# A change to a kernel

A Trainium2 kernel in raw Bass. Each change is traced through the code before it is run; then its result is given, and at the end why.

## The inputs

From the reference program:

~~~python
kernel_name = 'mk_seq_preln_d2_jaxref_r4_1acac3'
~~~

The reference program's inputs, by name, type and shape:

~~~text
L0_attn_x: float32 [4, 2048, 256]
L0_attn_ln1_w: float32 [256]
L0_attn_mu_r: float32 [256]
L0_attn_mu_k: float32 [256]
L0_attn_mu_v: float32 [256]
L0_attn_mu_w: float32 [256]
L0_attn_mu_g: float32 [256]
L0_attn_Wr: float32 [256, 256]
L0_attn_Wk: float32 [256, 256]
L0_attn_Wv: float32 [256, 256]
L0_attn_Wg: float32 [256, 256]
L0_attn_Wo: float32 [256, 256]
L0_attn_w0: float32 [256]
L0_attn_wA: float32 [256, 64]
L0_attn_wB: float32 [64, 256]
L0_attn_u: float32 [16, 16]
L0_attn_gn_w: float32 [16, 16]
L0_attn_gn_b: float32 [16, 16]
L0_attn_ln2_w: float32 [256]
L0_attn_ffn_w1: float32 [256, 1024]
L0_attn_ffn_w2: float32 [1024, 256]
L0_ffn_shared_up: float32 [2, 128, 256]
L0_ffn_shared_down: float32 [2, 256, 128]
L0_ffn_routed_up: float32 [16, 128, 256]
L0_ffn_routed_down: float32 [16, 256, 128]
L0_ffn_router_w: float32 [16, 256]
L1_attn_W_in: float32 [1024, 256]
L1_attn_W_conv: float32 [512, 1, 4]
L1_attn_b_conv: float32 [512]
L1_attn_W_x: float32 [32, 512]
L1_attn_W_dt: float32 [512, 512]
L1_attn_b_dt: float32 [512]
L1_attn_W_out: float32 [256, 512]
L1_attn_A_log: float32 [512, 16]
L1_attn_D: float32 [512]
L1_ffn_router_w0: float32 [256, 32]
L1_ffn_wg0: float32 [32, 256, 128]
L1_ffn_wu0: float32 [32, 256, 128]
L1_ffn_wd0: float32 [32, 128, 256]
L1_ffn_router_w1: float32 [256, 32]
L1_ffn_wg1: float32 [32, 256, 128]
L1_ffn_wu1: float32 [32, 256, 128]
L1_ffn_wd1: float32 [32, 128, 256]
~~~

## The kernel

This version passes the check below. Parts that the changes do not touch are left out, as marked.

~~~python
from contextlib import ExitStack
import concourse.bass as bass
from concourse import mybir
P = 128
ALU = mybir.AluOpType
ACT = mybir.ActivationFunctionType
F32 = mybir.dt.float32
EPS_LN = 1e-5
EPS_RMS = 1e-6
EPS_GN = 1e-5
LANE_STEP = 8192
A_COLS = ("mu_r", "mu_k", "mu_v", "mu_w", "mu_g", "ln1_w", "ln2_w", "w0", "u")
A_COLS_BY_VALUE = ("gn_w", "gn_b")
class Mark:
    def __init__(self, lane, ordinal, body):
        self.lane, self.ordinal, self.body = lane, ordinal, body
class Lane:
    def __init__(self, nc, engine, name, stack):
        self.engine = engine
        self.sem = stack.enter_context(nc.semaphore(name))
        self.pause = stack.enter_context(nc.semaphore(name + "_pause"))
        self.base, self.count, self.waited, self.body, self.last = 0, 0, {}, 0, None
    def begin(self, base, body):
        self.base, self.count, self.waited, self.body = base, 0, {}, body
    def mark(self, instruction):
        self.count += 1
        instruction.then_inc(self.sem, 1)
        self.last = Mark(self, self.count, self.body)
        return self.last
    def after(self, *marks):
        for m in marks:
            if m is None or m.body != self.body or self.waited.get(m.lane, 0) >= m.ordinal:
                continue
            self.waited[m.lane] = m.ordinal
            self.engine.wait_ge(m.lane.sem, m.lane.base + m.ordinal)
    def after_alone(self, *marks):
        self.after(*marks)
        self.engine.sem_inc(self.pause, 1)
    def finish(self):
        assert self.count < LANE_STEP
        if self.count:
            self.engine.wait_ge(self.sem, self.base + self.count)
        self.engine.sem_inc(self.sem, LANE_STEP - self.count)
class Lanes:
    def __init__(self, nc, phase, stack):
        self.pe = Lane(nc, nc.tensor, f"{phase}_pe", stack)
        self.act = Lane(nc, nc.scalar, f"{phase}_act", stack)
        self.dve = Lane(nc, nc.vector, f"{phase}_dve", stack)
        self.pool = Lane(nc, nc.gpsimd, f"{phase}_pool", stack)
        self.sp = Lane(nc, nc.sync, f"{phase}_sp", stack)
        self.all = [self.pe, self.act, self.dve, self.pool, self.sp]
        self.bodies = 0
    def begin(self, index):
        self.bodies += 1
        for lane in self.all:
            lane.begin(index * LANE_STEP + 1, self.bodies)
        for lane in self.all:
            for other in self.all:
                if other is not lane:
                    lane.engine.wait_ge(other.sem, other.base)
        self.sp.engine.sem_inc(self.sp.pause, 1)
    def prime(self):
        for lane in self.all:
            lane.engine.sem_inc(lane.sem, 1)
    def finish(self):
        for lane in self.all:
            lane.finish()
    def so_far(self):
        return [lane.last for lane in self.all if lane.last is not None]
class Banks:
    def __init__(self, tensor, first, count):
        self.tensor, self.first, self.count, self.turn = tensor, first, count, 0
        self.freed = [None] * count
    def begin(self):
        self.turn, self.freed = 0, [None] * self.count
    def take(self, lane):
        i = self.turn % self.count
        self.turn += 1
        assert self.freed[i] != "held"
        lane.after(self.freed[i])
        self.freed[i] = "held"
        return i, self.tensor[:, self.first + i, :]
    def claim(self, lane):
        while all(f == "held" for f in self.freed):
            yield
        while self.freed[self.turn % self.count] == "held":
            self.turn += 1
        return self.take(lane)
class Shared:
    def __init__(self, tensor):
        self.tensor, self.readers = tensor, []
    def claim(self, *lanes):
        for lane in lanes:
            lane.after(*self.readers)
        self.readers = []
class Background:
    def __init__(self, *streams):
        self.streams = [[rate, 0.0, list(stages)] for rate, stages in streams]
    def pull(self):
        for stream in self.streams:
            stream[1] += stream[0]
            while stream[1] >= 1 and stream[2]:
                stream[1] -= 1
                self.advance(stream[2])
            stream[1] = min(stream[1], 1.0)
    @staticmethod
    def advance(stages):
        try:
            next(stages[0])
        except StopIteration:
            stages.pop(0)
    def advance_all(self):
        for _, _, stages in self.streams:
            if stages:
                self.advance(stages)
    def drain(self, until=lambda: False):
        while any(stages for _, _, stages in self.streams) and not until():
            self.advance_all()
def abreast(*stages):
    stages = list(stages)
    while stages:
        for stage in list(stages):
            try:
                next(stage)
            except StopIteration:
                stages.remove(stage)
            yield
def load(nc, sem, pairs):
    for dst, src in pairs:
        nc.sync.dma_start(dst, src).then_inc(sem, 16)
    return 16 * len(pairs)
class Columns:
    sent = 0
def matmuls(nc, out, pairs):
    for n, (lhsT, rhs) in enumerate(pairs):
        Columns.sent += 2 * max(P, out.shape[1])
        last = nc.tensor.matmul(out, lhsT, rhs, start=(n == 0), stop=(n == len(pairs) - 1))
    return last
def layer0_phase(nc, psum, consts, I, L, sems, x_in, x_out, second_layer):
    C, D, H, DK, LORA, F = 512, 256, 16, 16, 64, 1024
    E, SH, TOP = 16, 2, 4
    KB, TL, HP, FB = D // P, C // P, P // DK, F // P
    NCH = x_in.shape[0] * x_in.shape[1] // C
    HALF = C // 2
    with ExitStack() as st, ExitStack() as scanning:
        sb = lambda name, shape, dt=F32: st.enter_context(nc.sbuf_tensor("a_" + name, shape, dt))
        brief = lambda name, shape, dt=F32: scanning.enter_context(nc.sbuf_tensor("a_" + name, shape, dt, side="right"))
        sem = lambda name: sems.enter_context(nc.semaphore("a_" + name))
        pe, act, dve, pool, sp = L.pe, L.act, L.dve, L.pool, L.sp
        s_load, s_mid, s_late, s_xa, s_vout, s_gout = sem("load"), sem("mid"), sem("late"), sem("xa"), sem("vout"), sem("gout")
        s_xb, s_store = ([sem(f"{n}{i}") for i in range(2)] for n in ("xb", "store"))
        W = {n: brief(n, [P, KB, D]) for n in ("Wr", "Wk", "Wv", "Wg")}
        W["Wo"] = sb("Wo", [P, KB, D])
        wA, wB = brief("wA", [P, KB, LORA]), brief("wB", [LORA, D])
        w1, w2 = sb("w1", [P, KB, F]), sb("w2", [P, FB, D])
        W_up, W_down = sb("W_up", [P, SH + E, KB, P]), sb("W_down", [P, SH + E, D])
        W_router = sb("W_router", [P, KB, E])
        same_head, of_head, to_value = sb("same_head", [P, P]), sb("of_head", [P, P]), sb("to_value", [P, DK // 4, 32])
        centre = sb("centre", [P, P])
        chunk_mask = sb("chunk_mask", [P, NCH + 1])
        names = A_COLS + A_COLS_BY_VALUE
        col_pack = sb("cols", [P, len(names), KB])
        cols = {n: col_pack[:, i, :] for i, n in enumerate(names)}
        ident, neghalf = consts["ident"], consts["neghalf"]
        rk = [brief(f"rk{i}", [P, 2, KB, C]) for i in range(2)]
        rv = [brief("rv0", [P, KB, C]), sb("rv1", [P, KB, C])]
        decay = [brief(f"decay{i}", [P, KB, C + 1]) for i in range(2)]
        gate = [brief("gate0", [P, KB, C]), sb("gate1", [P, KB, C])]
        NV, NS, NP = 6, 4, 6
        kv, S, prod = brief("kv", [P, NV, C + 1]), brief("S", [P, NS, C + 1]), brief("prod", [P, NP, C])
        v_rows = nc.dram_tensor("v_rows", (2, D, C), F32).ap()
        s_vrep = [sem(f"vrep{i}") for i in range(NV)]
        carry = sb("carry", [P, KB * DK])
        o, sq = sb("o", [P, KB, C]), sb("sq", [P, C])
        xa = sb("xa", [P, TL, D])
        x1 = xa
        xb = [sb(f"xb{i}", [P, TL, D]) for i in range(2)]
        ha, hb_ = brief("ha", [P, TL, D]), sb("hb", [P, TL, D])
        hT, xx = brief("hT", [P, KB, C + 1]), ha[:, :, :].rearrange("p t d -> p (t d)").rearrange("p (k c) -> p k c", k=KB)
        xm = [brief(f"xm{i}", [P, KB, C]) for i in range(2)]
        xT = [sb(f"xT{i}", [P, KB, C]) for i in range(2)]
        NHE, NHF, NG = 4, 2, 3
        hid_e, hid_f = sb("hid_e", [P, NHE, C]), sb("hid_f", [P, NHF, C])
        lora = sb("lora", [LORA, C])
        gates, gT = sb("gates", [P, TL, E]), lora[0:E, :]
        g_rows = nc.dram_tensor("g_rows", (2, E, C), F32).ap()
        g_rep, s_grep = sb("g_rep", [P, NG, C]), [sem(f"grep{i}") for i in range(NG)]
        small = lambda n: [sb(f"{n}{i}", [P, TL]) for i in range(3)]
        stats, mv = ([sb(f"{n}{i}", [P, TL, w]) for i in range(3)] for n, w in (("stats", 6), ("mv", 2)))
        rstd, shift, ms = small("rstd"), small("shift"), small("ms")
        ln_rstd, ln_shift = small("ln_rstd"), small("ln_shift")
        roots = sb("roots", [P, 2 * TL])
        ssq, eps_gn, eps_rms = sb("ssq", [P, TL]), consts["eps"], sb("eps_rms", [P, 1])
        R = {n: sb("router_" + n, w) for n, w in (("peak", [P, TL]), ("total", [P, TL]), ("prob", [P, TL, E]), ("best", [P, TL, 8]), ("chosen", [P, TL, E]))}
        L.prime()
        chunks_in = x_in.rearrange("b (c t p) d -> p (b c) t d", p=P, t=TL)
        nc.sync.dma_start(xa[:, :, :], chunks_in[:, 0, :, :]).then_inc(s_xa, 16)
        loaded_first = load(nc, s_load, [(ident[:, :], I["ident"]), (col_pack[:, :, :], I["a_cols"]), (chunk_mask[:, :], I["chunk_mask"])])
        loaded_mid = load(nc, s_mid, [(wA[:, :, :], I["a_wA"]), (wB[:, :], I["L0_attn_wB"])] + [(W[n][:, :, :], I["a_" + n]) for n in ("Wk", "Wr", "Wv", "Wg")] +
                          [(of_head[:, :], I["of_head"]), (to_value[:, :, :], I["to_value"]), (same_head[:, :], I["same_head"])])
        loaded_late = load(nc, s_late, [(W["Wo"][:, :, :], I["a_Wo"]), (w1[:, :, :], I["a_w1"]), (w2[:, :, :], I["a_w2"]),
                                        (W_up[:, :, :, :], I["b_up"]), (W_down[:, :, :], I["b_down"]), (W_router[:, :, :], I["b_router"])])
        L.begin(0)
        dve.mark(nc.vector.memset(neghalf[:, :], -0.5))
        dve.mark(nc.vector.memset(eps_gn[:, :], EPS_GN))
        m_set = dve.mark(nc.vector.memset(eps_rms[:, :], EPS_RMS))
        assert EPS_GN == EPS_LN
        dve.mark(nc.vector.memset(carry[:, :], 0.0))
        dve.mark(nc.vector.memset(hT[:, :, C], 0.0))
        dve.mark(nc.vector.memset(kv[:, :, 0], 0.0))
        for i in range(2):
            m_first = dve.mark(nc.vector.memset(decay[i][:, :, 0], 1.0))
        dve.engine.wait_ge(s_load, loaded_first)
        dve.after(m_first)
        dve.mark(nc.vector.tensor_scalar(col_pack[:, len(A_COLS):, :], col_pack[:, len(A_COLS):, :], 0.5, None, ALU.mult))
        for lane in (act, pool):
            lane.after(m_set)
        for lane in (act, pe):
            lane.engine.wait_ge(s_load, loaded_first)
        chunk_of = lambda view, c: view[:, c, :, :]
        chunks_out = x_out.rearrange("(c t p) d -> p c t d", p=P, t=TL)
        OB, EB, FD, G = 0, Banks(psum, 2, 2), Banks(psum, 4, 1), Banks(psum, 5, 3)
        flat = lambda ap: ap.rearrange("p a b -> p (a b)")
        m_done, in_small, now, ends = {}, [], [0], []
        def is_done(*names):
            return all(n in m_done for n in names)
        def rest(steps):
            until = now[0] + steps
            for _ in range(3 * steps):
                if now[0] >= until:
                    break
                yield
# ... lines 233 to 248 left out
        def log_root(v, square, eps, m):
            nc.scalar.preload_act_table_set("natural_log_exp_and_others")
            act.after(m)
            m = act.mark(nc.scalar.activation(v[:, :], square, ACT.Ln, bias=eps[:, 0:1]))
            act.after(m)
            return act.mark(nc.scalar.activation(v[:, :], v[:, :], ACT.Exp, scale=-0.5))
        def shifted(i, scale, m):
            dve.after(m)
            return dve.mark(nc.vector.scalar_tensor_tensor(out=shift[i][:, :], in0=mv[i][:, :, 0], scalar=-1.0, in1=scale, op0=ALU.mult, op1=ALU.mult))
        def scaled(dst, src, scale, bias):
            for t in range(TL):
                if t == TL // 2:
                    yield
                if bias is None:
                    m = act.mark(nc.scalar.activation(dst[:, t, :], src[:, t, :], ACT.Copy, scale=scale[:, t:t + 1]))
                else:
                    m = act.mark(nc.scalar.activation(dst[:, t, :], src[:, t, :], ACT.Identity, scale=scale[:, t:t + 1], bias=bias[:, t:t + 1]))
            return m
        def transposed(src, dst, m_src, scale=None):
            marks = []
            for kb in range(KB):
                i, bank = yield from G.claim(pe)
                pe.after(m_src)
                for t in range(TL):
                    m = nc.tensor.transpose(bank[:, t * P:(t + 1) * P], src[:, t, kb * P:(kb + 1) * P], ident[:, :])
                Columns.sent += TL * P
                m = pe.mark(m)
                yield
# ... lines 277 to 284 left out
        def load_xa(c):
            sp.after(m_done.get(("xa free", c - 1)), *(m_done["x1 free", c - 3] if c >= 3 else []))
            nc.sync.dma_start(xa[:, :, :], chunk_of(chunks_in, c)).then_inc(s_xa, 16)
        def load_xb(c):
            slot = c % 2
            if c >= 2:
                sp.engine.wait_ge(s_store[slot], 16 * (c // 2))
            nc.sync.dma_start(xb[slot][:, :, :], chunk_of(chunks_in, c)).then_inc(s_xb[slot], 16)
        def before(c):
# ... lines 294 to 311 left out
            act.after(m_halo)
            marks = yield from transposed(ha, lambda kb: hT[:, kb, 1:C + 1], m, lambda kb: cols["ln1_w"][:, kb:kb + 1])
            yield
            m_xx = []
            for kb in range(KB):
                dve.after(*marks)
                m_xx.append(dve.mark(nc.vector.tensor_tensor(xx[:, kb, :], hT[:, kb, 0:C], hT[:, kb, 1:C + 1], ALU.subtract)))
            xm_free = [m_done.get(("xm free", c - 1, i)) for i in range(2)]
            def mixed(n, mu):
                buf = xm[n % 2]
                dve.after(xm_free[n % 2])
                for kb in range(KB):
                    dve.after(m_xx[kb])
                    m = dve.mark(nc.vector.scalar_tensor_tensor(out=buf[:, kb, :], in0=xx[:, kb, :], scalar=cols[mu][:, kb:kb + 1],
                                                                in1=hT[:, kb, 1:C + 1], op0=ALU.mult, op1=ALU.add))
                return buf, m
            def project(n, mu, w, dst, free):
                buf, m_x = mixed(n, mu)
                yield
                for ob in range(KB):
                    i, bank = yield from G.claim(pe)
                    pe.after(m_x)
                    m = xm_free[n % 2] = pe.mark(matmuls(nc, bank, [(w[:, kb, ob * P:(ob + 1) * P], buf[:, kb, :]) for kb in range(KB)]))
                    yield
                    act.after(m, *free)
                    m = G.freed[i] = act.mark(nc.scalar.copy(dst[:, ob, :], bank))
                return m
            while c >= 2 and not is_done(("scanned", c - 2)):
                yield
            scanned = m_done.get(("scanned", c - 2), [])
            buf, m = mixed(0, "mu_w")
            yield
            while in_small:
                yield
            in_small.append("lora")
            i, bank = yield from G.claim(pe)
            if c == 0:
                pe.engine.wait_ge(s_mid, loaded_mid)
                dve.engine.wait_ge(s_mid, loaded_mid)
                m_done["centre"] = dve.mark(nc.vector.tensor_tensor(centre[:, :], ident[:, :], same_head[:, :], ALU.subtract))
            pe.after(m)
            m = xm_free[0] = pe.mark(matmuls(nc, bank[0:LORA, :], [(wA[:, kb, :], buf[:, kb, :]) for kb in range(KB)]))
            yield
            act.after(m)
            if m_done.get("stored gates", 0):
                act.engine.wait_ge(s_gout, 16 * m_done["stored gates"])
            m_lora = G.freed[i] = act.mark(nc.scalar.activation(lora[:, :], bank[0:LORA, :], ACT.Tanh))
            yield
            products = []
            for ob in range(KB):
                i, bank = yield from G.claim(pe)
                pe.after(m_lora)
                m = m_done["lora free"] = pe.mark(matmuls(nc, bank, [(wB[:, ob * P:(ob + 1) * P], lora[:, :])]))
                products.append((i, bank, m))
            yield
            for ob, (i, bank, m) in enumerate(products):
                act.after(m, *scanned)
                m = G.freed[i] = act.mark(nc.scalar.activation(decay[slot][:, ob, 1:C + 1], bank, ACT.Exp, bias=cols["w0"][:, ob:ob + 1]))
                act.after(m)
                m_decay = act.mark(nc.scalar.activation(decay[slot][:, ob, 1:C + 1], decay[slot][:, ob, 1:C + 1], ACT.Exp, scale=-1.0))
            in_small.clear()
            yield
            m_k = yield from project(1, "mu_k", W["Wk"], kT, scanned)
            m_r = yield from project(2, "mu_r", W["Wr"], rT, scanned)
            yield from rest(2)
            ruk = xm[1]
            dve.after(m_r, m_k, xm_free[1])
            for kb in range(KB):
                m_ruk = dve.mark(nc.vector.scalar_tensor_tensor(out=ruk[:, kb, :], in0=rT[:, kb, :], scalar=cols["u"][:, kb:kb + 1],
                                                                in1=kT[:, kb, :], op0=ALU.mult, op1=ALU.mult))
            while c >= 2 and not is_done(("normed", c - 2, 1)):
                yield
            normed = [m_done.get(("normed", c - 2, kb)) for kb in range(KB)]
            xm_free[1] = m_ruk
            buf, m_x = mixed(4, "mu_v")
            yield
            for ob in range(KB):
                i, bank = yield from G.claim(pe)
                pe.after(m_x)
                m = xm_free[0] = pe.mark(matmuls(nc, bank, [(W["Wv"][:, kb, ob * P:(ob + 1) * P], buf[:, kb, :]) for kb in range(KB)]))
                yield
                act.after(m, *normed)
                m_v = G.freed[i] = act.mark(nc.scalar.copy(vT[:, ob, :], bank))
            yield
            sp.after(m_v)
            nc.sync.dma_start(v_rows[slot].rearrange("(k p) t -> p k t", p=P), vT[:, :, :]).then_inc(s_vout, 16)
            m_done["stored", c] = True
            if c == 0:
                m_done["ready", c] = [m_k, m_r, m_decay]
            buf, m_x = mixed(6, "mu_g")
            m_done["mixed", c] = m_x
            yield
            for ob in range(KB):
                i, bank = yield from G.claim(pe)
                pe.after(m_x)
                m = xm_free[0] = pe.mark(matmuls(nc, bank, [(W["Wg"][:, kb, ob * P:(ob + 1) * P], buf[:, kb, :]) for kb in range(KB)]))
                yield
                act.after(m, *normed)
                m = act.mark(nc.scalar.activation(gate[slot][:, ob, :], bank, ACT.Tanh, scale=0.5))
                yield from rest(1)
                dve.after(m)
                m = G.freed[i] = dve.mark(nc.vector.scalar_tensor_tensor(out=gate[slot][:, ob, :], in0=gate[slot][:, ob, :], scalar=1.0, in1=bank,
                                                                         op0=ALU.add, op1=ALU.mult))
                m_done["gate", c, ob] = m
            for kb in range(KB):
                i, bank = yield from G.claim(pe)
                pe.after(m_ruk)
                m = xm_free[1] = pe.mark(matmuls(nc, bank, [(of_head[:, :], ruk[:, kb, :])]))
                yield from rest(1)
                dve.after(m, m_v)
# ... lines 422 to 424 left out
            for i in range(2):
                m_done["xm free", c, i] = xm_free[i]
            m_done["ready", c] = [m_k, m_r, m_decay]
        def head_norm(c, kb):
# ... lines 429 to 450 left out
            act.after(m)
            m = G.freed[i] = act.mark(nc.scalar.activation(sqk, bank, ACT.Ln, bias=eps_gn[:, 0:1]))
            act.after(m)
            m = act.mark(nc.scalar.activation(sqk, sqk, ACT.Exp, scale=-0.5))
            yield from rest(1)
            dve.after(m, m_even)
            m = m_done["o free bank", c, kb] = dve.mark(nc.vector.scalar_tensor_tensor(out=ok, in0=psum[:, OB + kb, :], scalar=cols["gn_w"][:, kb:kb + 1],
                                                                                       in1=sqk, op0=ALU.mult, op1=ALU.mult))
            dve.after(m, m_done["gate", c, kb])
            m = dve.mark(nc.vector.scalar_tensor_tensor(out=ok, in0=ok, scalar=cols["gn_b"][:, kb:kb + 1], in1=gate[slot][:, kb, :], op0=ALU.add, op1=ALU.mult))
            m_done["normed", c, kb] = m
        def attention_out(c):
# ... lines 463 to 470 left out
            yield from rest(1)
            products = []
            for half in range(2):
                i, bank = yield from G.claim(pe)
                pe.after(m_done["normed", c, 0], m_done["normed", c, 1])
                for t in range(2):
                    at = (2 * half + t) * P
                    m = matmuls(nc, bank[:, t * D:(t + 1) * D], [(o[:, kb, at:at + P], W["Wo"][:, kb, :]) for kb in range(KB)])
                products.append((i, bank, pe.mark(m)))
                if half == 1:
                    m_done["o free", c] = products[half][2]
                yield
            while c + 2 < NCH and not is_done(("xa free", c + 2)):
# ... lines 484 to 488 left out
            m_added = []
            for half, (i, bank, m) in enumerate(products):
                dve.after(m, m_x1)
                part = flat(x1[:, 2 * half:2 * half + 2, :])
                m = G.freed[i] = dve.mark(nc.vector.tensor_tensor(part, part, bank, ALU.add))
                m_added.append(m)
# ... lines 495 to 514 left out
            h2T = xT[slot]
            marks = yield from transposed(hb_, lambda kb: h2T[:, kb, :], m, lambda kb: cols["ln2_w"][:, kb:kb + 1])
            m_done["hb free", c] = marks[-1]
            m_done["h2T", c] = marks
        def feed_forward(c):
            slot = c % 2
            marks, h2T = m_done["h2T", c], xT[slot]
            hid = {}
            for half in range(2):
                for f in range(FB // 2 + 1):
                    if f < FB // 2:
                        i, bank = yield from G.claim(pe)
                        pe.after(*marks)
                        for s in range(2):
                            at = (2 * f + s) * P
                            m = matmuls(nc, bank[:, s * HALF:(s + 1) * HALF], [(w1[:, kb, at:at + P], h2T[:, kb, half * HALF:(half + 1) * HALF]) for kb in range(KB)])
                        m = pe.mark(m)
                        if half == 1 and f == FB // 2 - 1:
                            m_done["h2T free", c] = m
                    yield
# ... lines 535 to 538 left out
                    if f > 0:
                        r = (f - 1) % NHF
                        pe.after(hid[r])
                        for s in range(2):
                            for t in range(2):
                                first, final = f == 1 and s == 0 and t == 0, f == FB // 2 and s == 1 and t == 1
                                m_down = nc.tensor.matmul(sums[:, t * D:(t + 1) * D], hid_f[:, r, s * HALF + t * P:s * HALF + (t + 1) * P], w2[:, 2 * (f - 1) + s, :],
                                                          start=first, stop=final, skip_group_check=True)
                        Columns.sent += 8 * D
                        m_down = m_done["hid_f free", r] = pe.mark(m_down)
                    yield
                    if f < FB // 2:
                        r = f % NHF
                        act.after(m, m_done.get(("hid_f free", r)))
                        hid[r] = G.freed[i] = act.mark(nc.scalar.activation(hid_f[:, r, :], bank, ACT.Gelu))
                ends.append(feed_forward_out(c, half, j, sums, m_down))
        def feed_forward_out(c, half, j, sums, m_down):
            yield from rest(1)
            dve.after(m_down, m_done["summed x", c])
            part = flat(xb[c % 2][:, 2 * half:2 * half + 2, :])
            FD.freed[j] = m_done["mid", c, half] = dve.mark(nc.vector.tensor_tensor(part, part, sums, ALU.add))
        def expert_inputs(c):
            slot = c % 2
# ... lines 562 to 590 left out
            act.after(m)
            m = act.mark(nc.scalar.activation(prob[:, :, :], prob[:, :, :], ACT.Exp))
            yield from rest(1)
            dve.after(m, m_done.get(("gates free", c - 1)))
# ... lines 595 to 613 left out
            for t in range(TL):
                m = nc.tensor.transpose(bank[0:E, t * P:(t + 1) * P], gates[:, t, :], ident[:, :])
            m = m_done["gates free", c] = pe.mark(m)
            yield
            while in_small:
                yield
            act.after(m, m_done.get("lora free"))
            if c >= 1:
                act.engine.wait_ge(s_gout, 16 * c)
# ... lines 623 to 629 left out
            for k in range(NG):
                fetch_gate(c, k)
            m_done["gates", c] = True
        def fetch_gate(c, e):
            if e == 0:
                sp.engine.wait_ge(s_gout, 16 * c + 16)
            n = c * E + e
            sp.after(m_done.get(("gate used", n - NG)))
            nc.sync.dma_start(g_rep[:, n % NG, :], g_rows[c % 2, e:e + 1, :].rearrange("a t -> (a t)").partition_broadcast(P)).then_inc(s_grep[n % NG], 16)
        def experts(c):
# ... lines 640 to 644 left out
            NE = SH + E
            for e in range(NE + 3):
# ... lines 647 to 652 left out
                if q >= 0:
# ... lines 654 to 659 left out
                    for t in range(TL):
                        m_down = nc.tensor.matmul(banks[t // 2][1][:, (t % 2) * D:(t % 2 + 1) * D], hid_e[:, r, t * P:(t + 1) * P], W_down[:, q, :],
                                                  start=(q == 0 and t % 2 == 0), stop=(q == NE - 1 and t % 2 == 1), skip_group_check=True)
                    Columns.sent += 8 * D
                    m_down = m_done["hid_e free", r] = pe.mark(m_down)
                yield
# ... lines 666 to 683 left out
        def experts_out(c, banks, m_down):
            slot = c % 2
            xb_ = xb[slot]
            yield from rest(2)
            dve.after(m_down, m_done["read x", c])
            for half, (i, bank) in enumerate(banks):
                part = flat(xb_[:, 2 * half:2 * half + 2, :])
                m = EB.freed[i] = dve.mark(nc.vector.tensor_tensor(part, part, bank, ALU.add))
            yield
            sp.after(m)
            nc.sync.dma_start(chunk_of(chunks_out, c), xb_[:, :, :]).then_inc(s_store[slot], 16)
            m_done["out", c] = True
        def block_work(expert_chunk, ff_chunk):
            work = experts(expert_chunk) if expert_chunk is not None else iter(())
            more, fed = True, ff_chunk is None
            while more or not fed:
                if not fed and is_done(("h2T", ff_chunk)):
                    yield from feed_forward(ff_chunk)
                    fed = True
                if more:
                    more = next(work, "end") != "end"
                yield
        steps = KB * DK
        CHAIN_RATE, BEFORE_RATE, NORM_RATE, LEAD = 3, 1.3, 1.5, 3
        PACE = 4800
# ... lines 709 to 715 left out
            def fetch_channel(g, s, c):
                hb, v = divmod(s, DK)
                sp.after(m_scan.get(g - NV))
                at = hb * P + 32 * (v % 4) + 8 * (v // 4)
                rows = v_rows[c % 2, at:at + HP, :]
                nc.sync.dma_start(kv[:, g % NV, 1:C + 1], rows.unsqueeze(1).broadcast_to([HP, DK, C])).then_inc(s_vrep[g % NV], 16)
# ... lines 722 to 798 left out
        def stages(c):
            def prepare():
                main, chain, inputs, ahead = [], [], [], [first] if c == 0 else []
                if c >= 1:
                    main.append(block_work(c - 2 if c >= 2 else None, c - 1))
                    chain.append(attention_out(c - 1))
                    inputs.append(expert_inputs(c - 1))
                if c + 1 < NCH:
                    ahead.append(before(c + 1))
                return main, chain, inputs, ahead, [head_norm(c, 0)]
            return prepare
# ... lines 810 to 820 left out
        def wait_stored(engine, chunks=None):
            for slot in range(2):
                engine.wait_ge(s_store[slot], 16 * (NCH // 2 if chunks is None else len(range(slot, chunks, 2))))
# ... lines 824 to 826 left out
def layer1_phase(nc, psum, consts, I, L, sems, Z, route_of, x_in, x_out):
    C, D, E, N, KC = 512, 256, 512, 16, 4
    KB, EB, TL, NCH = D // P, E // P, C // P, x_in.shape[0] // C
    PER_SEQ = 4
    NE, GR, TOP, EX = Z.ne, Z.GROUPS, Z.TOP, Z.EXPERTS
    AX = mybir.AxisListType.X
    with ExitStack() as st, ExitStack() as early:
        sb = lambda name, shape, dt=F32: st.enter_context(nc.sbuf_tensor("c_" + name, shape, dt))
        soon = lambda name, shape, dt=F32: early.enter_context(nc.sbuf_tensor("c_" + name, shape, dt, side="right"))
        sem = lambda name: sems.enter_context(nc.semaphore("c_" + name))
        pe, act, dve, pool, sp = L.pe, L.act, L.dve, L.pool, L.sp
        s_load, s_rest, s_xa, s_xb, s_store, s_bout = (sem(n) for n in ("load", "rest", "xa", "xb", "store", "bout"))
# ... lines 839 to 844 left out
        W_B = soon("W_B", [P, EB, N])
        col_pack = soon("cols", [P, EB, N + KC + 3])
        A = col_pack[:, :, 0:N]
# ... lines 848 to 854 left out
        B = tmp[0:N, 1, :]
        norm[0] = small(soon, 0)
        NB = 4
        b_rows = nc.dram_tensor("b_rows", (2, N, C), F32).ap()
        s_brep = [sem(f"brep{i}") for i in range(N // NB)]
        s_sorted = [sem(f"sorted{i}") for i in range(2)]
        NR, NX, DA, ND = 8, 6, 3, 3
# ... lines 862 to 865 left out
        G, YB = Banks(psum, 0, 3), 6
        G.freed = [*bank_marks, "held"]
        per_chunk = 16 * TL * Z.picks
        m_done = {}
        def is_done(*names):
            return all(n in m_done for n in names)
        LAG, POOL_LAG, GAP, SIZES_FROM = 2, 5, 6, 38
        def pause(n):
            for _ in range(n):
                yield
        def normalise(src, dst, buf, m_src, m_free):
            stats, mv, rstd, shift = (buf[n] for n in ("stats", "mv", "rstd", "shift"))
            dve.after(*m_src)
# ... lines 879 to 916 left out
        def load_xa(c):
            sp.after(m_done.get(("xa free", c - 1)))
            nc.sync.dma_start(xa[:, :, :], chunk_of(chunks_in, c)).then_inc(s_xa, 16)
        def load_xb(c):
            if c >= 1:
                sp.engine.wait_ge(s_store, c * 16)
                sp.after(m_done["xb free", c - 1])
            nc.sync.dma_start(xb[:, :, :], chunk_of(chunks_in, c)).then_inc(s_xb, 16)
# ... lines 925 to 946 left out
        def prepare(c):
            dve.engine.wait_ge(s_xa, c * 16 + 16)
            m = yield from normalise(xa, xa, norm[0], (), ())
            yield
            marks = yield from transposed(xa, xT, KB, m, [m_done.get(("xT free", c - 1))])
            m_done["xa free", c] = marks[-1]
            if c + 1 < NCH:
                load_xa(c + 1)
            m_done["xT", c] = marks
# ... lines 956 to 1073 left out
        def staggered(stages, gap):
            running, k = [], 0
            while stages or running:
                if stages and k % gap == 0:
                    running.append(stages.pop(0))
                k += 1
                for stage in list(running):
                    if next(stage, "end") == "end":
                        running.remove(stage)
                yield
# ... lines 1084 to 1211 left out
        AFTER_RATE, MAIN_RATE, SORT_RATE, AHEAD = 1.2, 0.8, 0.4, 2
        def fetch_rows(c, k, m):
            if k == 0:
                sp.engine.wait_ge(s_bout, c * 16 + 16)
            sp.after(m)
            nc.sync.dma_start(Brep[:, k * NB:(k + 1) * NB, :], b_rows[c % 2, k * NB:(k + 1) * NB, :].partition_broadcast(P)).then_inc(s_brep[k], 16)
# ... lines 1218 to 1222 left out
            def begin_sizes(c):
                if not is_done(("sizes", c)):
                    m_done["sizes", c] = True
                    due.append(sizes(c))
                    if c + 1 < NCH:
                        next_in.append(prepare(c + 1))
# ... lines 1229 to 1309 left out
        G.freed[2] = last_bank
# ... lines 1311 to 1322 left out
        R = router_buffers(nc, st, "c", GR, EX, TOP)
# ... lines 1324 to 1337 left out
        route.scanned = scanned_out
def router(nc, L, G, xT, W_router, R, iota, weights, groups, experts, top, lag=1):
    TL, KB = 4, 2
    NE = groups * experts
# ... lines 1342 to 1344 left out
    i, bank = yield from G.claim(pe)
# ... lines 1346 to 1380 left out
    dve.mark(nc.vector.scalar_tensor_tensor(out=weights, in0=best[:, :, 0:top], scalar=0.5, in1=per_total.unsqueeze(2).broadcast_to([P, rows, top]), op0=ALU.mult, op1=ALU.mult))
# ... lines 1382 to 1387 left out
def router_buffers(nc, st, name, groups, experts, top):
    rows = 4 * groups
    shapes = {"peak": [P, rows], "total": [P, rows], "prob": [P, rows, experts], "best": [P, rows, 8], "index_f": [P, rows, top],
              "onehot": [P, rows, top, experts], "chosen": [P, rows, experts]}
    R = {n: st.enter_context(nc.sbuf_tensor(f"{name}_{n}", s, F32)) for n, s in shapes.items()}
    R["mv"] = st.enter_context(nc.sbuf_tensor(f"{name}_router_mv", [P, 4, 2], F32))
    R["rstd"] = st.enter_context(nc.sbuf_tensor(f"{name}_router_rstd", [P, 4], F32))
    R["index"] = st.enter_context(nc.sbuf_tensor(f"{name}_index", [P, rows, 8], mybir.dt.uint32))
    return R
class SortedExperts:
    GROUPS, EXPERTS, TOP, SLOTS = 2, 32, 2, 128
# ... lines 1399 to 1401 left out
        self.tiles = tokens * self.TOP // self.SLOTS + self.EXPERTS
# ... lines 1403 to 1411 left out
class Route:
    def __init__(self, nc, st, tokens, sorted_rows):
        Z = self.sizes = SortedExperts(tokens)
        self.sorted_rows = sorted_rows
        sb = lambda name, shape, dt=F32: st.enter_context(nc.sbuf_tensor("route_" + name, shape, dt))
        self.weights = sb("weights", [P, tokens // P, Z.picks])
        self.room, self.to_annex = sb("room", [P, Z.ne]), sb("to_annex", [P, Z.ne])
        self.xn = [sb(f"xn{i}", [P, 4, Z.width]) for i in range(2)]
        self.to_row = sb("to_row", [P, 2, 4, Z.picks], mybir.dt.int32)
        self.ahead = sb("ahead", [P, 5, Z.ne])
        self.tri, self.ones = sb("tri", [P, P]), sb("ones", [P, P])
def sorted_experts_phase(nc, psum, consts, I, L, sems, route, x_in, results, out):
    Z = route.sizes
    C, D = 512, 256
    KB, TL, TT = D // P, C // P, x_in.shape[0] // P
    PK, NE, E, TOP, GR, SL = Z.picks, Z.ne, Z.EXPERTS, Z.TOP, Z.GROUPS, Z.SLOTS
    NCH, NT = TT // TL, Z.tiles
    I32 = mybir.dt.int32
    WE = (KB + 1) * 2 * P
    weights, ones, before, ident = route.weights, route.ones, route.ahead[:, TL, :], consts["ident"]
    NX, NY, N3, NID, AHEAD = 8, 6, 4, 16, 6
    BLOCK = 4
    with ExitStack() as st:
        sb = lambda name, shape, dt=F32: st.enter_context(nc.sbuf_tensor("d_" + name, shape, dt))
        sem = lambda name: sems.enter_context(nc.semaphore("d_" + name))
        pe, act, dve, pool, sp = L.pe, L.act, L.dve, L.pool, L.sp
        s_load, s_out = sem("load"), sem("out")
# ... lines 1439 to 1441 left out
        LATE = 8
        PLACES = 2 * E - LATE
        w = st.enter_context(nc.sbuf_tensor("d_w", [P, PLACES * WE], F32, side="right"))
        UNIT = 2 * TOP * D
        units = TT // 2
        SECOND, LATER = (PLACES - E) * WE, (PLACES - LATE) * WE
        acc = w[:, LATER - TT * D:LATER].rearrange("p (t d) -> p t d", d=D)
        BEFORE = LATER - TT * D
# ... lines 1450 to 1457 left out
        counts, free, whole = sb("counts", [NE, 1]), sb("free", [NE, 1]), sb("whole", [NE, 1], I32)
# ... lines 1459 to 1463 left out
        def passing(rows, width):
            scratch[0] += width
            return w[0:rows, scratch[0] - width:scratch[0]]
        plan, of_f, pad_f = passing(NE, NE + NT + GR), passing(1, 2 * GR * NT), passing(1, NE)
        unused, aside, turn, late = (passing(1, GR * NT) for _ in range(4))
        PITCH, ROOM, ANNEX, ANNEXES, ZEROS = (n // SL for n in (Z.pitch, Z.room, Z.annex, Z.annexes, Z.zeros))
        one_row = passing(1, NT)
        to_end, tile_no, in_group = plan[:, 0:NE], plan[:, NE:NE + NT], plan[:, NE + NT:]
        def fetch_weights(g, n):
            at = (PLACES - 2 - (g * E + 2 * n) % PLACES) * WE
            block = w[:, at:at + 2 * WE].rearrange("p (e k) -> p e k", e=2)
            nc.sync.dma_start(block, I["d_experts"][2 * n + g * E:2 * n + g * E + 2].rearrange("e p k -> p e k")).then_inc(s_w[2 * n // BLOCK], 16)
        sp.after(*route.scanned)
        EARLY = 6
# ... lines 1478 to 1569 left out
        TB, GU, HT, DN = (Banks(psum, i, 2) for i in (0, 2, 4, 6))
        m_T, m_xT, m_up, m_h, m_hT, m_hx, m_dn, m_y, m_to = ({} for _ in range(9))
        at_row, at_w, at_pad = {}, {}, {}
        def numbers(table, at, engine, last):
            return nc.values_load_multi_w_load_instructions(table[0:1, at:at + 4], engines=[engine], min_val=0, max_val=last,
                                                            skip_runtime_bounds_check_because="the plan is clamped on the chip")[1]
        padded = lambda block: 16 * (BLOCK + (block % (E // BLOCK) == 0))
        def pad(block):
            g = block * BLOCK // E
            if block * BLOCK % E == 0:
                nc.sync.dma_start(tiles_of[g][ZEROS], zeros[:, :]).then_inc(s_pad[block], 16)
            for row in numbers(of_pad, block * BLOCK, nc.sync.engine, Z.rows - SL):
                nc.sync.dma_start(route.sorted_rows[g][bass.ds(row, SL), :], zeros[:, :]).then_inc(s_pad[block], 16)
        def fetch_rows(j):
            if j % BLOCK == 0 and j % NT < E:
                block = (j // NT * E + j % NT) // BLOCK
                sp.engine.wait_ge(s_pad[block], padded(block))
            if j % 4 == 0:
                for k, v in enumerate(numbers(of_tile, (j // NT * 2 + 1) * NT + j % NT, nc.sync.engine, Z.rows // SL - 1)):
                    at_row[j + k] = v
            sp.after(m_T.get(j - NX), m_to.get(j - NX))
            nc.sync.dma_start(xs[:, j % NX, :], row_of(j, at_row.pop(j))).then_inc(s_x[j % NX], 16)
        def scatter(j):
            pool.after_alone(m_y[j], m_to[j])
            nc.gpsimd.indirect_dma_start(out=results[j // NT], in_=ys[:, j % NY, :], in_offset=None,
                                         out_offset=bass.IndirectOffsetOnAxis(ap=to_row[:, j % NID:j % NID + 1], axis=0),
                                         bounds_check=Z.results + NID * P - 1).then_inc(s_y[j % NY], 16)
        def fetch_sums(c):
            sp.after(m_dn[NT - 1])
            nc.sync.dma_start(acc[:, c * TL:(c + 1) * TL, :], chunk_of(x_in, c)).then_inc(s_acc[c], 16)
        m_used = {}
        def fetch_results(g, u):
            if u == 0:
                sp.after(m_dn[(g + 1) * NT - 1])
                for slot in range(NY):
                    sp.engine.wait_ge(s_y[slot], 16 * len(range(slot, (g + 1) * NT, NY)))
            n = (NG0, NG1)[g]
            sp.after(m_used.get((g, u - n, TOP - 1)))
            nc.sync.dma_start(got[u % n], results_of[g][:, u, :, :, :]).then_inc(s_got[u % n], 16)
        def got_before(i):
            return len(range(i, units, NG0)) if i < NG0 else 0
        def add_results(g, u, k):
            i = u % (NG0, NG1)[g]
            if k == 0:
                dve.engine.wait_ge(s_got[i], 16 * (u // (NG0, NG1)[g] + 1 + (got_before(i) if g else 0)))
                if g == 0 and u % 2 == 0:
                    dve.engine.wait_ge(s_acc[u // 2], 16)
            dve.after(m_used.get((g, u, k - 1)))
            for t in range(2):
                m = dve.mark(nc.vector.scalar_tensor_tensor(out=acc[:, 2 * u + t, :], in0=got[i][:, t, k, :], scalar=weights[:, 2 * u + t, g * TOP + k:g * TOP + k + 1],
                                                            in1=acc[:, 2 * u + t, :], op0=ALU.mult, op1=ALU.add))
            m_used[g, u, k] = m
        sp.after(m_plan, m_pad, m_zeros)
        pe.after(m_plan)
        PADS = 3
        for block in range(PADS):
            pad(block)
        for slot in range(2):
# ... lines 1628 to 1735 left out
def build(nc, I, out):
    with ExitStack() as st:
        T, D = out.shape[0] * out.shape[1], out.shape[2]
        consts = {"ident": st.enter_context(nc.sbuf_tensor("ident", [P, P], F32)),
                  "eps": st.enter_context(nc.sbuf_tensor("eps", [P, 1], F32)),
                  "neghalf": st.enter_context(nc.sbuf_tensor("neghalf", [P, 8], F32))}
        psum = st.enter_context(nc.psum_tensor("psum", [P, 8, 512], F32))
        x2, x3 = (nc.dram_tensor(n, (T, D), F32).ap() for n in ("x2", "x3"))
        sorted_rows = [nc.dram_tensor(f"sorted_rows{g}", (SortedExperts(T).rows, SortedExperts(T).width), F32).ap() for g in range(SortedExperts.GROUPS)]
        results = [nc.dram_tensor(f"results{g}", (SortedExperts(T).results + 16 * P, D), F32).ap() for g in range(SortedExperts.GROUPS)]
        L, sems = Lanes(nc, "all", st), st
        routes = []
        def route_of():
            routes.append(Route(nc, st, T, sorted_rows))
            return routes[0]
# ... lines 1751 to 1756 left out
def next_or_end(stages, value):
    try:
        stages.send(value)
    except StopIteration:
        return True
    return False
def shape_constants():
# ... lines 1764 to 1766 left out
    mask = np.tile((np.arange(chunks + 1) % per_seq != 0)[None, :], (P, 1))
    tokens, per_group = 4 * 2048, 32
    Z = SortedExperts(tokens)
    e, tiles = np.arange(Z.ne), np.arange(Z.tiles)
    same_group = e[:, None] // per_group == e[None, :] // per_group
    room = np.tile(np.arange(per_group) * Z.pitch, Z.GROUPS)[None, :]
    plan = [same_group & (e[:, None] <= e[None, :]), np.tile(tiles, (Z.ne, 1)), e[:, None] // per_group == np.arange(Z.GROUPS)[None, :]]
# ... lines 1774 to 1777 left out
    return {"same_head": (p[:, None] % 8 == p[None, :] % 8).astype(np.float32) / dk, "to_value": to_value,
            "of_head": (h[:, None] == p[None, :] % 8).astype(np.float32),
            "tri": (p[:, None] < p[None, :]).astype(np.float32), "d_plan": np.concatenate([a.astype(np.float32) for a in plan], axis=1),
            "d_room": np.tile(room, (P, 1)).astype(np.float32), "d_aside_row": (p[:, None] + P * np.arange(16)[None, :]).astype(np.float32),
            "token_row": (Z.TOP * (p[:, None] + P * np.arange(4)[None, :])).astype(np.float32),
            "iota": np.tile(np.arange(32, dtype=np.float32), (P, 1)), "ident": np.eye(P, dtype=np.float32),
            "chunk_mask": mask.astype(np.float32)}
def value_order():
    import numpy as np
    p = np.arange(P)
    rows = (p % 8) * 16 + (p % 32) // 8 * 4 + p // 32
    return np.concatenate([rows, rows + P])
def by_rows(w):
    return w.reshape(-1, P, w.shape[-1]).transpose(1, 0, 2)
# ... lines 1792 to 1799 left out
    cols = [i["L0_attn_" + n].reshape(-1) for n in A_COLS] + [i["L0_attn_" + n].reshape(-1)[order] for n in A_COLS_BY_VALUE]
# ... lines 1801 to 1822 left out
def kernel(**inputs):
# ... lines 1824 to 1830 left out
    for name, a in list(layouts(inputs).items()) + list(shape_constants().items()):
        a = _np.ascontiguousarray(a)
        arrays[f"in_{name}"] = a
        aps[name] = nc.dram_tensor(f"in_{name}", a.shape, _mybir.dt.from_np(a.dtype), kind="ExternalInput").ap()
    out = nc.dram_tensor("out_x", inputs["L0_attn_x"].shape, _mybir.dt.float32, kind="ExternalOutput").ap()
# ... lines 1836 to 1839 left out
~~~

## The check

Each version is built for the chip and then run in the instruction-level simulator with its race detector on. The run must end, and the outputs must be finite and agree with the reference within bounds. A version can fail by a data race, a semaphore race, a deadlock, NaN or inf, wrong values, a read of memory that it has not written, or a refusal by the build. The simulator fills memory that was never written with NaN and refuses most reads of bytes that still belong to an earlier tile.

## Change 1, to the kernel above

~~~diff
--- before.py
+++ after.py
@@ -151,7 +151,7 @@
         s_xb, s_store = ([sem(f"{n}{i}") for i in range(2)] for n in ("xb", "store"))
         W = {n: brief(n, [P, KB, D]) for n in ("Wr", "Wk", "Wv", "Wg")}
         W["Wo"] = sb("Wo", [P, KB, D])
-        wA, wB = brief("wA", [P, KB, LORA]), brief("wB", [LORA, D])
+        wA, wB = brief("wA", [P, KB, LORA]), brief("wB", [2 * LORA, D])
         w1, w2 = sb("w1", [P, KB, F]), sb("w2", [P, FB, D])
         W_up, W_down = sb("W_up", [P, SH + E, KB, P]), sb("W_down", [P, SH + E, D])
         W_router = sb("W_router", [P, KB, E])
@@ -181,7 +181,8 @@
         xT = [sb(f"xT{i}", [P, KB, C]) for i in range(2)]
         NHE, NHF, NG = 4, 2, 3
         hid_e, hid_f = sb("hid_e", [P, NHE, C]), sb("hid_f", [P, NHF, C])
-        lora = sb("lora", [LORA, C])
+        CH = C // 2
+        lora = sb("lora", [2 * LORA, C])
         gates, gT = sb("gates", [P, TL, E]), lora[0:E, :]
         g_rows = nc.dram_tensor("g_rows", (2, E, C), F32).ap()
         g_rep, s_grep = sb("g_rep", [P, NG, C]), [sem(f"grep{i}") for i in range(NG)]
@@ -196,7 +197,7 @@
         chunks_in = x_in.rearrange("b (c t p) d -> p (b c) t d", p=P, t=TL)
         nc.sync.dma_start(xa[:, :, :], chunks_in[:, 0, :, :]).then_inc(s_xa, 16)
         loaded_first = load(nc, s_load, [(ident[:, :], I["ident"]), (col_pack[:, :, :], I["a_cols"]), (chunk_mask[:, :], I["chunk_mask"])])
-        loaded_mid = load(nc, s_mid, [(wA[:, :, :], I["a_wA"]), (wB[:, :], I["L0_attn_wB"])] + [(W[n][:, :, :], I["a_" + n]) for n in ("Wk", "Wr", "Wv", "Wg")] +
+        loaded_mid = load(nc, s_mid, [(wA[:, :, :], I["a_wA"]), (wB[0:LORA, :], I["L0_attn_wB"]), (wB[LORA:, :], I["L0_attn_wB"])] + [(W[n][:, :, :], I["a_" + n]) for n in ("Wk", "Wr", "Wv", "Wg")] +
                           [(of_head[:, :], I["of_head"]), (to_value[:, :, :], I["to_value"]), (same_head[:, :], I["same_head"])])
         loaded_late = load(nc, s_late, [(W["Wo"][:, :, :], I["a_Wo"]), (w1[:, :, :], I["a_w1"]), (w2[:, :, :], I["a_w2"]),
                                         (W_up[:, :, :, :], I["b_up"]), (W_down[:, :, :], I["b_down"]), (W_router[:, :, :], I["b_router"])])
@@ -350,23 +351,34 @@
                 dve.engine.wait_ge(s_mid, loaded_mid)
                 m_done["centre"] = dve.mark(nc.vector.tensor_tensor(centre[:, :], ident[:, :], same_head[:, :], ALU.subtract))
             pe.after(m)
-            m = xm_free[0] = pe.mark(matmuls(nc, bank[0:LORA, :], [(wA[:, kb, :], buf[:, kb, :]) for kb in range(KB)]))
+            for kb in range(KB):
+                for half in range(2):
+                    m = nc.tensor.matmul(bank[half * LORA:(half + 1) * LORA, 0:CH], wA[:, kb, :], buf[:, kb, half * CH:(half + 1) * CH],
+                                         start=(kb == 0), stop=(kb == KB - 1), skip_group_check=True)
+                Columns.sent += 2 * CH
+            m = xm_free[0] = pe.mark(m)
             yield
             act.after(m)
             if m_done.get("stored gates", 0):
                 act.engine.wait_ge(s_gout, 16 * m_done["stored gates"])
-            m_lora = G.freed[i] = act.mark(nc.scalar.activation(lora[:, :], bank[0:LORA, :], ACT.Tanh))
+            m_lora = G.freed[i] = act.mark(nc.scalar.activation(lora[:, 0:CH], bank[:, 0:CH], ACT.Tanh))
             yield
             products = []
             for ob in range(KB):
                 i, bank = yield from G.claim(pe)
-                pe.after(m_lora)
-                m = m_done["lora free"] = pe.mark(matmuls(nc, bank, [(wB[:, ob * P:(ob + 1) * P], lora[:, :])]))
-                products.append((i, bank, m))
-            yield
-            for ob, (i, bank, m) in enumerate(products):
-                act.after(m, *scanned)
-                m = G.freed[i] = act.mark(nc.scalar.activation(decay[slot][:, ob, 1:C + 1], bank, ACT.Exp, bias=cols["w0"][:, ob:ob + 1]))
+                products.append((i, bank))
+            pe.after(m_lora)
+            for ob, half in ((0, 0), (0, 1), (1, 0), (1, 1)):
+                m = nc.tensor.matmul(products[half][1][:, ob * CH:(ob + 1) * CH], wB[half * LORA:(half + 1) * LORA, ob * P:(ob + 1) * P],
+                                     lora[half * LORA:(half + 1) * LORA, 0:CH], start=True, stop=True, skip_group_check=True)
+            Columns.sent += 2 * C
+            m = m_done["lora free"] = pe.mark(m)
+            yield
+            act.after(m, *scanned)
+            for ob in range(KB):
+                for half, (i, bank) in enumerate(products):
+                    m = G.freed[i] = act.mark(nc.scalar.activation(decay[slot][:, ob, 1 + half * CH:1 + (half + 1) * CH], bank[:, ob * CH:(ob + 1) * CH], ACT.Exp,
+                                                                   bias=cols["w0"][:, ob:ob + 1]))
                 act.after(m)
                 m_decay = act.mark(nc.scalar.activation(decay[slot][:, ob, 1:C + 1], decay[slot][:, ob, 1:C + 1], ACT.Exp, scale=-1.0))
             in_small.clear()
~~~

### Trace

1. Hunks in diff order.
- Hunk 1: `wB` grows from [64, 256] to [128, 256].
- Hunk 2: `CH = 256`; `lora` grows from [64, 512] to [128, 512]; `gT` stays `lora[0:E, :]`.
- Hunk 3: `L0_attn_wB` is loaded twice, into `wB[0:64]` and `wB[64:]`, on `s_mid`.
- Hunk 4a: the wA product becomes four matmuls into one G bank, partitions 0:64 and 64:128, columns 0:256; one mark on the last.
- Hunk 4b: Tanh reads `bank[:, 0:CH]` and writes `lora[:, 0:CH]`.
- Hunk 4c: two G banks are claimed first, `pe.after(m_lora)` follows, then four K=64 matmuls in order (ob, half); the bank is chosen by half, the columns by ob.
- Hunk 4d: one `act.after(m, *scanned)`, then four Exp reads of PSUM; `G.freed[i]` is assigned inside both loops.

2. Space and loads. Bytes per partition do not change: `wB` 1024, `lora` 2048; only the partition count rises. `loaded_mid` is `16 * len(pairs)`: 9 pairs gave 144, 10 pairs give 160. `pe.engine.wait_ge(s_mid, loaded_mid)` at c == 0 waits for the full count, so both halves of `wB` have landed before the first matmul reads them. The two DMAs write disjoint partitions.

3. Does the wA group accumulate correctly with two `start=True` in one bank? Order: (kb0, half0) start, partitions 0:64; (kb0, half1) start, partitions 64:128; (kb1, half0); (kb1, half1). The Trainium skill, "PSUM — Partial Sum Buffer", states that a first matmul clears the written-bits of the bank only on the 32-partition quadrants it writes, and that groups in different quadrants of one bank are independent. Half 0 covers quadrants 0-1, half 1 quadrants 2-3, so the second start leaves half 0's bits set and kb1 adds on both. Both operands start at partition 0 with K=128; the outputs start at 0 and 64, which are column tiles, and the same page allows column tiles to share a bank on disjoint partitions. Result: partitions 0:64 hold tokens 0:256, partitions 64:128 tokens 256:512.

4. Tanh. `act.after(m)` waits on the mark of the fourth matmul. The Trainium skill, "TensorE: Matmul & The Clock Gate", states that matmuls start and end in program order, so one increment on the last covers all four. The read `bank[:, 0:CH]` is exactly what step 3 wrote. The write overlaps `gT` in partitions 0:16, columns 0:256; the `s_gout` wait on `"stored gates"` still stands in front of it. The previous chunk's wB matmuls read `lora`; they precede this chunk's wA matmuls on PE, and `act.after(m)` waits for the later ones. The other direction, `act.after(m, m_done.get("lora free"))` in `expert_inputs`, now gets the mark of the fourth wB matmul, the last reader.

5. Claims. G has banks 5, 6, 7. The lora bank holds the mark `m_lora` after Tanh, not "held". The earlier code also held two banks across the `yield` before freeing them, so the peak of two holds is unchanged; the difference is that no matmul is issued between the claims. If the first claim succeeds and the second finds all held, `claim` yields until another stage assigns its mark. The printed stages `transposed`, `feed_forward` and the projections hold one bank and free it after a yield; `attention_out` holds two, and its lines between are left out. The old code held bank one in the same way while claiming bank two, since `G.freed[i]` was set only after the loop, so the pattern of holds has not moved. `take` calls `lane.after(self.freed[i])` for each bank, so PE waits for their earlier readers. If one claimed bank is the lora bank, the wait is on `m_lora` itself.

6. The wB matmuls by hand, with banks X = `products[0]` and Y = `products[1]`, distinct because X is "held" when Y is claimed.
- (0,0): X[:, 0:256] = wB[0:64, 0:128].T @ lora[0:64, 0:256].
- (0,1): Y[:, 0:256] = wB[64:128, 0:128].T @ lora[64:128, 0:256].
- (1,0): X[:, 256:512] = wB[0:64, 128:256].T @ lora[0:64, 0:256].
- (1,1): Y[:, 256:512] = wB[64:128, 128:256].T @ lora[64:128, 0:256].
Is a row-tile bank conflict created? Row tile 0 writes only X and row tile 64 writes only Y, so no bank takes writes from two row tiles within the group. Both operands of each matmul start on the same partition, 0 or 64. The second `start=True` in a bank clears bits and keeps data, and nothing accumulates afterwards, so columns 0:256 survive. Columns 256:512 of `lora` are not read.

7. Could the next user of X or Y, with another row tiling, write beside these matmuls? It goes through `take`, which waits on an ACT mark; that ACT instruction stands behind `act.after(m, *scanned)` with `m` the last wB matmul, so the earlier write has finished.

8. The Exp reads. ob 0: half 0 reads X[0:256] into `decay[:, 0, 1:257]`; half 1 reads Y[0:256] into `decay[:, 0, 257:513]`; ob 1 does the same from columns 256:512 into `decay[:, 1, ...]`. X is tokens 0:256 and Y tokens 256:512, its column block ob the output channels ob, with bias `w0[:, ob]`. The mapping matches step 6, and 513 = C + 1 is in bounds. All four PE writes end before any ACT read, through the single mark.

9. Are the banks freed too early? `G.freed[i]` is set at ob 0 and overwritten at ob 1. No `yield` lies between `act.after(m, *scanned)` and `in_small.clear()`, so no other stage can claim in between; the values left are the ob 1 marks, each the last read of its bank. A wait for that ordinal on ACT's semaphore also counts the ob 0 increments.

10. Same-engine order. With ACT ordinals n+1 (ob0 half0), n+2 (ob0 half1), `act.after(m)` waits for `act.sem >= base + n + 2`, which needs both increments, each attached to its activation. The in-place Exp n+3 over 1:513 therefore reads both finished halves. ob 1 repeats this with n+4, n+5, n+6. `m_decay` = n+6 counts all six. The wait on `scanned` now comes once, before the first write to `decay[slot]`, and ACT's queue is FIFO, so all later writes stand behind it. Two more ACT marks per chunk and one PE mark fewer are small against `LANE_STEP` 8192; the total count sits in left-out lines.

11. `Columns.sent` changes: the wA part adds 1024 instead of 2048, the wB part 1024 instead of 2048. Its use lies in the left-out `scans` lines and is not traced; the printed waits above rest on marks, not on that pace.

12. Weighing. No certain fault appears in values, ordering or operands. The riskiest new access is the pair of row-tiled matmuls running side by side, closed by `products[half][1]`, which gives each row tile its own bank; next is the two starts in one bank, closed by `bank[half * LORA:(half + 1) * LORA, 0:CH]` on separate quadrants. What remains is a shifted interleaving through code not printed. The version is expected to pass.

Verdict before the run: it passes the check (chance of passing: 85 in 100).

### Result

The version passed the check. It also gave the right result on a Trainium2 chip.

## Why change 1 passed

A near version failed with a data race:

~~~text
PsumBankConflict: PSUM bank conflict (core 0): PE WRITE(psum) and the earlier PE WRITE(psum) both use PSUM bank 6, partitions 0-31, and nothing orders them: the earlier instruction is PE instruction #14 and engine PE is only synchronized with PE instructions through #12. PSUM collision: two Tensor Engine matmuls from different row tiles (stationary operands at SBUF partitions 64 and 0, tiling mode 64x128) write the same PSUM bank quadrant (partitions 0-127 and 0-127) without ordering. The PE array runs different row tiles of one tiling mode concurrently; on trn2 this is NRT error 1004 (PSUM_COLLISION) at 4 or more fp32 columns per matmul and silently wrong sums at 1-2 columns.
[cut]
~~~

From that version to this one:

~~~diff
--- before.py
+++ after.py
@@ -369,14 +369,15 @@
                 products.append((i, bank))
             pe.after(m_lora)
-            for ob, half in ((0, 0), (1, 1), (1, 0), (0, 1)):
-                m = nc.tensor.matmul(products[ob][1][:, half * CH:(half + 1) * CH], wB[half * LORA:(half + 1) * LORA, ob * P:(ob + 1) * P],
+            for ob, half in ((0, 0), (0, 1), (1, 0), (1, 1)):
+                m = nc.tensor.matmul(products[half][1][:, ob * CH:(ob + 1) * CH], wB[half * LORA:(half + 1) * LORA, ob * P:(ob + 1) * P],
                                      lora[half * LORA:(half + 1) * LORA, 0:CH], start=True, stop=True, skip_group_check=True)
             Columns.sent += 2 * C
-            m = m_lora_free = m_done["lora free"] = pe.mark(m)
-            yield
-            for ob, (i, bank) in enumerate(products):
-                m = m_lora_free
-                act.after(m, *scanned)
-                m = G.freed[i] = act.mark(nc.scalar.activation(decay[slot][:, ob, 1:C + 1], bank, ACT.Exp, bias=cols["w0"][:, ob:ob + 1]))
+            m = m_done["lora free"] = pe.mark(m)
+            yield
+            act.after(m, *scanned)
+            for ob in range(KB):
+                for half, (i, bank) in enumerate(products):
+                    m = G.freed[i] = act.mark(nc.scalar.activation(decay[slot][:, ob, 1 + half * CH:1 + (half + 1) * CH], bank[:, ob * CH:(ob + 1) * CH], ACT.Exp,
+                                                                   bias=cols["w0"][:, ob:ob + 1]))
                 act.after(m)
                 m_decay = act.mark(nc.scalar.activation(decay[slot][:, ob, 1:C + 1], decay[slot][:, ob, 1:C + 1], ACT.Exp, scale=-1.0))
~~~

The weakest place is the four K=64 wB matmuls. With `wB` and `lora` stacked on partitions 0:64 and 64:128, the `half` 0 and `half` 1 products are two row tiles of the array.

The rule comes from the Trainium skill, "PSUM — Partial Sum Buffer": column tiles may share a bank on disjoint partitions, but different row tiles may not write one bank at once without synchronization. The message agrees, adding that the array runs such tiles concurrently.

The line that keeps it right is `products[half][1][:, ob * CH:(ob + 1) * CH]`: one bank per row tile, `ob` choosing only the columns.

The near version used `products[ob][1][:, half * CH:(half + 1) * CH]`, so each bank took writes from both tiles with no wait between. Its message names bank 6, "stationary operands at SBUF partitions 64 and 0" and tiling mode 64x128. The earlier is #14, with PE synchronized only through #12; likely these are (1,1) and then (1,0), both into `products[1]`. Disjoint columns and the order `(0, 0), (1, 1), (1, 0), (0, 1)` did not separate them. That version on a chip: not run.

The per-half Exp reads follow the new layout, behind `act.after(m, *scanned)` on the last matmul's mark.

The trace in hindsight. Step 6 decided it: row tile 0 writes only X, row tile 64 only Y, which is the line the near version lacks. Step 12 ranked that risk first.

Step 5 goes beyond the printed code in "`transposed`, `feed_forward` and the projections hold one bank and free it after a yield": the printed part of `transposed` ends at the `yield` and shows no `G.freed` line. That claim rested on left-out lines.

Steps 5, 10 and 11 left open the holds in `attention_out`, the count against `LANE_STEP` and the shifted pace; the run ended and passed, which settles them for this schedule. The correct chip result supports step 3's two starts on separate quadrants.

To carry over. When a change stacks small-K operands on different SBUF partition ranges so that matmuls become row tiles of one tiling mode, list bank and quadrant against start partition for each matmul: every bank quadrant must take unsynchronized writes of that mode from one row tile only, and disjoint columns or issue order do not separate two.
